# A change to a kernel

A Trainium2 kernel in raw Bass. Each change is traced through the code before it is run; then its result is given, and at the end why.

## The inputs

The reference program's inputs, by name, type and shape:

~~~text
x: float32 [2, 64, 64, 128]
L0_conv_w_qkv: float32 [128, 384]
L0_conv_pos_emb_h: float32 [127, 32]
L0_conv_pos_emb_w: float32 [127, 32]
L1_conv_w_in: float32 [128, 512]
L1_conv_conv_w: float32 [3, 3, 1, 256]
L1_conv_conv_b: float32 [256]
L1_conv_w_xproj: float32 [256, 40]
L1_conv_w_dt: float32 [8, 256]
L1_conv_b_dt: float32 [256]
L1_conv_A_log: float32 [256, 16]
L1_conv_D_param: float32 [256]
L1_conv_ln_w: float32 [256]
L1_conv_ln_b: float32 [256]
L1_conv_w_out: float32 [256, 128]
L2_attn_w_query: float32 [128, 128]
L2_attn_w_key: float32 [128, 128]
L2_attn_w_value: float32 [128, 128]
L2_ffn_sigma: float32 [16]
L2_ffn_phi: float32 [4096, 16]
L2_ffn_M_u: float32 [4, 3, 128, 128]
L2_ffn_M_phi_plus: float32 [4, 16, 128, 128]
L2_ffn_M_phi_minus: float32 [4, 16, 128, 128]
L2_ffn_log_weights: float32 [4]
L2_ffn_gumbel: float32 [4]
L3_attn_Wk: float32 [8, 64, 128]
L3_attn_Wq: float32 [8, 64, 128]
L3_attn_Wv: float32 [8, 128, 128]
L3_ffn_router_w: float32 [128, 8]
L3_ffn_router_b: float32 [8]
L3_ffn_expert_w: float32 [8, 128, 128]
L3_ffn_expert_b: float32 [8, 128]
~~~

## The kernel

This version passes the check below. Parts that the changes do not touch are left out, as marked.

~~~python
from contextlib import ExitStack
import concourse.bass as bass
from concourse import mybir
F32 = mybir.dt.float32
F32R = mybir.dt.float32r
ALU = mybir.AluOpType
ACT = mybir.ActivationFunctionType
AX = mybir.AxisListType
P = 128
BATCH = 2
SIDE = 64
L = SIDE * SIDE
TOK = BATCH * L
TW = 512
NT = TOK // TW
NTB = L // TW
KT = L // P
class Mem:
    def __init__(self, nc, stage):
        self.nc, self.stage, self.stack, self.blocks, self.held = nc, stage, ExitStack(), ExitStack(), []
# ... lines 21 to 32 left out
    def sb(self, name, shape, dtype=F32):
        return self.stack.enter_context(self.nc.sbuf_tensor(f"{self.stage}_{name}", shape, dtype))
    def ps(self, name, shape, dtype=F32):
        return self.stack.enter_context(self.nc.psum_tensor(f"{self.stage}_ps_{name}", shape, dtype))
    def sem(self, name):
        self.held.append(self.stack.enter_context(self.nc.semaphore(f"{self.stage}_sem_{name}")))
        return self.held[-1]
    def block(self):
        return self.blocks.enter_context(self.nc.Block())
class Chain:
    def __init__(self, eng, sem):
        self.eng, self.sem, self.n = eng, sem, 0
    def step(self, ins):
        self.n += 1
        ins.then_inc(self.sem, 1)
    def done(self):
        self.eng.wait_ge(self.sem, self.n)
    def link(self, ins):
        self.step(ins)
        self.done()
def group_norm(nc, stage, x, xn, group_mean, eps, addend=None, x_sum=None):
    with Mem(nc, stage) as m:
        xs = m.sb("x", [P, TOK])
        more = m.sb("addend", [P, TOK]) if addend is not None else None
        xo = m.sb("xn", [P, TOK])
        added, sum_stored = m.sem("added"), m.sem("sum_stored")
# ... lines 59 to 64 left out
        var = m.sb("variance", [P, BATCH, 1])
        std = m.sb("deviation", [P, BATCH, 1])
        rstd = m.sb("reciprocal", [P, BATCH, 1])
        gps = m.ps("sums", [P, BATCH, 2])
        loaded, weights = m.sem("loaded"), m.sem("weights")
        own, moments, sums, variance, deviation = (m.sem(n) for n in ("own", "moments", "sums", "variance", "deviation"))
        normed, stored = m.sem("normed"), m.sem("stored")
# ... lines 72 to 126 left out
    LOT = 4
    LOTS, COLS = NT // LOT, LOT * TW // P
    with Mem(nc, stage) as m:
        xs, xc, sq = m.sb("x", [P, TOK]), m.sb("centred", [P, TOK]), m.sb("square", [P, TOK])
        cm, ident = m.sb("channel_mean", [P, P]), m.sb("ident", [P, P])
        epst = m.sb("eps", [P, 1])
        std, rstd = m.sb("deviation", [P, LOTS, COLS]), m.sb("reciprocal", [P, LOTS, COLS])
        mean_ps, var_ps, wide_ps = m.ps("mean", [P, 2, TW]), m.ps("variance", [P, 2, TW]), m.ps("reciprocal", [P, 2, TW])
        weights, own, loaded = m.sem("weights"), m.sem("own"), [m.sem(f"loaded{q}") for q in range(LOTS)]
        mean, centred, squared, variance, deviation, recip, spread, normed, stored = (
            m.sem(n) for n in ("mean", "centred", "squared", "variance", "deviation", "recip", "spread", "normed", "stored"))
        block = m.block()
        def at(t):
            return slice(t * TW, (t + 1) * TW)
# ... lines 141 to 155 left out
            def take_variance(t):
                q, k = t // LOT, t % LOT
                pe.wait_ge(squared, t + 1)
                if k == 0 and q >= 2:
                    pe.wait_ge(deviation, q - 1)
                for n in range(TW // P):
                    col = k * (TW // P) + n
                    ins = pe.matmul(var_ps[:, q % 2, col:col + 1], sq[:, t * TW + n * P:t * TW + (n + 1) * P], cm[:, 0:1], start=True, stop=True)
                ins.then_inc(variance, 1)
            def spread_out(t):
                q, k = t // LOT, t % LOT
                pe.wait_ge(recip, q + 1)
                if t >= 2:
                    pe.wait_ge(normed, t - 1)
                for n in range(TW // P):
                    col = k * (TW // P) + n
                    ins = pe.matmul(wide_ps[:, t % 2, n * P:(n + 1) * P], rstd[:, q, col:col + 1].to_broadcast((P, P)), ident[:, :], start=True, stop=True)
                ins.then_inc(spread, 1)
# ... lines 174 to 199 left out
            def normalise(t):
                dve.wait_ge(spread, t + 1)
                dve.tensor_tensor(xc[:, at(t)], xc[:, at(t)], wide_ps[:, t % 2, :], ALU.mult).then_inc(normed, 1)
            def invert(q):
                dve.wait_ge(deviation, q + 1)
                dve.reciprocal(rstd[:, q, :], std[:, q, :]).then_inc(recip, 1)
# ... lines 206 to 219 left out
def bias_attention(nc, stage, xn, att, w_heads, emb_h, emb_w, cells_in, ident_in, sums, inverses):
    HEADS, D = 4, 32
    SCALE = 1.0 / float(D) ** 0.5
    QT, KC = TW // P, L // TW
# ... lines 224 to 226 left out
    SLOTS, LAG = 8, 3
# ... lines 228 to 232 left out
    plan = [(0, "q", 0), (0, "q", 1), (1, "q", 2), (2, "q", 3), (2, "q", 4), (3, "q", 5), (4, "q", 6), (4, "q", 7),
            (5, "k", 7), (6, "k", 0), (6, "h", 0), (7, "h", 1), (7, "h", 2), (8, "h", 3), (8, "k", 1), (9, "h", 4), (9, "h", 5),
            (10, "h", 6), (10, "h", 7), (11, "w", 0), (11, "w", 1), (12, "w", 2), (12, "k", 2), (13, "w", 3), (13, "w", 4),
            (14, "w", 5), (15, "w", 6), (15, "w", 7), (16, "k", 3), (18, "k", 4), (22, "k", 5), (26, "k", 6), (27, "v", 0), (KT, "v", 1)]
    jobs = [(kind, t) for _, kind, t in plan]
    place = [(3, 4, 7)[n % 3] if n < 13 else (3, 4, 5, 7)[n % 4] if n < 28 else (5, 7)[n % 2] for n in range(len(plan))]
    number = {job: n for n, job in enumerate(jobs)}
    for kind, t, bank in (("k", 5, 5), ("k", 6, 5), ("v", 0, 7), ("v", 1, 5)):
        place[number[kind, t]] = bank
    before = [max((k for k in range(n) if place[k] == place[n]), default=None) for n in range(len(plan))]
    JOBS, SPLITS = len(jobs), sum(kind != "h" for kind, _ in jobs)
    FIRST_KEYS = (7, 0, 1, 2, 3, 4, 5, 6)
    FIRST_UNITS = {16: 3, 17: 3, 18: 3, 19: 3, 20: 3, 21: 3, 22: 2, 23: 2, 24: 2, 25: 2, 26: 2, 27: 2, 28: 2}
# ... lines 246 to 250 left out
        part = []
# ... lines 252 to 259 left out
    with Mem(nc, stage) as m:
        xs = m.sb("xn", [P, L])
# ... lines 262 to 264 left out
        ident = m.sb("ident", [P, P])
# ... lines 266 to 277 left out
        col, rc, wide = m.sb("sums", [P, QT]), m.sb("inverse", [P, QT]), m.sb("inverse_wide", [D, TW])
        ps = m.ps("all", [P, 8, TW])
        const, parts_ok, tables_ok = m.sem("const"), m.sem("parts_ok"), m.sem("tables_ok")
        image_in, w_in, qm_in, last_in = m.sem("image_in"), m.sem("w_in"), m.sem("qm_in"), m.sem("last_in")
        filled, copied, split = m.sem("filled"), m.sem("copied"), m.sem("split")
        max_filled, max_taken, max_ok = m.sem("max_filled"), m.sem("max_taken"), m.sem("max_ok")
        bias_turned, turned, own, shifted = m.sem("bias_turned"), m.sem("turned"), m.sem("own"), m.sem("shifted")
# ... lines 285 to 288 left out
        sum_out, sum_in, inverse_out, inverse_in, stored = (
            m.sem(n) for n in ("sum_out", "sum_in", "inverse_out", "inverse_in", "stored"))
# ... lines 291 to 347 left out
            def store(row):
                it, j = row // NTB, row % NTB
                b, h = it // HEADS, it % HEADS
                sp.wait_ge(divided, row + 2)
                sp.dma_start(att[h * D:(h + 1) * D, b * L + j * TW:b * L + (j + 1) * TW], o32[:, :]).then_inc(stored, 16)
# ... lines 353 to 592 left out
        def _(dve):
# ... lines 594 to 625 left out
            def invert(row):
                dve.wait_ge(sum_in, 16 * (row + 1))
                if row:
                    dve.wait_ge(inverse_out, 16 * row)
                dve.reciprocal(rc[:, :], col[:, :]).then_inc(inverted, 1)
# ... lines 631 to 636 left out
            def reduce_unit(row, u):
                dve.wait_ge(max_filled, row * UNITS + (u + 1))
                tile, chunk = (u // KC, u % KC) if row % NTB else (u % QT, FIRST_KEYS[u // QT])
                dst = mx64[:, tile, chunk * (TW // SIDE):(chunk + 1) * (TW // SIDE)]
# ... lines 641 to 706 left out
INNER_TILES, STATES, RANK, DIRS = 2, 16, 8, 4
SPAN, STEPS, HALF = 64, 63, 32
SPANS = (L - 1) // STEPS
def scan_order(image, direction):
    part, (step, _), base = list(image.ap[0]), image.ap[1], image.offset
    if direction == 0:
        return image.rearrange("p (a c) -> p a c", c=SIDE)
    if direction == 1:
        return image.rearrange("p (a c) -> p c a", c=SIDE)
# ... lines 716 to 722 stand in the diff
    TILES = TW // P
    PIECE = 2 * TW
    PIECES = L // PIECE
    last = NTB - 1
# ... lines 727 to 733 stand in the diff
        for ct in range(INNER_TILES):
            for t in range(NTB):
                if ct + 1 < INNER_TILES:
                    plan += [("step", b, ct + 1, t)]
                plan += [("orders", b, ct, TILES * t + j) for j in range(TILES)]
    number = {job: n for n, job in enumerate(plan)}
# ... lines 740 to 743 left out
        kind, b, ct, t = job
# ... lines 745 to 748 left out
    act_number = {job: n for n, job in enumerate(job for job in act_jobs if job[0] not in on_dve)}
    def dve_at(i):
        g, t = i // KT, i % KT
        return dve_number["orders", g // INNER_TILES, g % INNER_TILES, t] + 1
# ... lines 753 to 759 stand in the diff
        diag = m.sb("conv_diagonals", [P, INNER_TILES, 9, P])
        padded = m.sb("padded", [P, PADW, PADW])
# ... lines 762 to 764 left out
        one = m.sb("one", [P, 1])
# ... lines 766 to 779 stand in the diff
        def _(sp):
            for dst, src in ((wi, w_in), (cw, conv_w), (cb, conv_b), (bd, b_dt), (wx, w_x), (wd[2 * STATES:, :], w_dt), (ident, ident_in)):
# ... lines 782 to 793 stand in the diff
                sp.wait_ge(act_taken, act_number["bc", b, 0, last] + 1)
                windows = bass.AP(bcs[STATES:2 * STATES, :].tensor, bcs[STATES:2 * STATES, :].offset, [list(bcs[STATES:2 * STATES, :].ap[0]), [STEPS, SPANS], [1, SPAN]])
                sp.dma_start(c_windows[b].rearrange("k (n t) -> n k t", n=STATES), windows).then_inc(bc_stored, 16)
                sp.wait_ge(rows_ok, b + 1)
                for part, table in enumerate((high_rows, low_rows)):
                    sp.dma_start(b_t[part, b].rearrange("(j p) n -> p j n", p=P), table[:, :].bitcast(F32).rearrange("p (j n) -> p j n", n=STATES)).then_inc(rows_stored, 16)
                for ct in range(INNER_TILES):
                    g = b * INNER_TILES + ct
                    for piece in range(PIECES):
                        sp.wait_ge(delta_ok, serial(b, ct, piece, PIECES) + 1)
                        sp.dma_start(delta[g, :, piece * PIECE:(piece + 1) * PIECE], s[:, ct, piece * PIECE:(piece + 1) * PIECE]).then_inc(delta_stored, 16)
                    for j in range(KT):
                        n = g * KT + j
                        sp.wait_ge(rounded, n + 1)
# ... lines 808 to 815 stand in the diff
            sp.wait_ge(delta_stored, 16 * BATCH * INNER_TILES * PIECES)
# ... lines 817 to 819 left out
        def _(pe):
            pe.wait_ge(const, 112)
            pe.wait_ge(diagonals, 18)
            for n, (kind, b, ct, t) in enumerate(plan):
                if n >= 8:
                    before = plan[n - 8]
                    if before[0] in on_dve:
                        pe.wait_ge(dve_taken, dve_number[before] + 1)
# ... lines 828 to 837 stand in the diff
                        src = padded[:, ROWS * t + tap // 3:ROWS * t + tap // 3 + ROWS, tap % 3:tap % 3 + SIDE]
                        ins = pe.matmul(bank.rearrange("p (r c) -> p r c", c=SIDE), diag[:, ct, tap, :], src, start=(tap == 0), stop=(tap == 8))
                elif kind == "bc":
                    pe.wait_ge(act_taken, act_number["conv", b, 1, last] + 1)
                    for k in range(INNER_TILES):
                        ins = pe.matmul(bank[0:2 * STATES + RANK, :], wx[:, k, :], xa[:, k, cols], start=(k == 0), stop=(k == INNER_TILES - 1))
                elif kind == "rows":
                    pe.wait_ge(act_taken, act_number["bc", b, 0, last] + 1)
                    for j in range(KT):
                        ins = pe.transpose(bank[:, j * STATES:(j + 1) * STATES], bcs[0:STATES, j * P:(j + 1) * P], ident[0:STATES, 0:STATES])
                elif kind == "step":
                    pe.wait_ge(act_taken, act_number["bc", b, 0, t] + 1)
# ... lines 850 to 857 left out
        def _(act):
# ... lines 859 to 863 left out
            act.wait_ge(const, 112)
            act.wait_ge(border, 1)
            for kind, b, ct, t in act_jobs:
# ... lines 867 to 871 left out
                else:
                    n = number[kind, b, ct, t]
                    act.wait_ge(filled, n + 1)
                    bank = ps[:, n % 8, :]
                if kind == "inner":
                    if t == 0 and g:
                        act.wait_ge(filled, number["conv", (g - 1) // 2, (g - 1) % 2, PE_CONV - 1] + 1)
# ... lines 879 to 889 stand in the diff
                        act.wait_ge(made, b * INNER_TILES * NTB)
                    act.activation(xa[:, ct, cols], bank, ACT.Silu, bias=cb[:, ct:ct + 1]).then_inc(act_taken, 1)
                elif kind == "bc":
                    if t == 0 and b:
                        act.wait_ge(bc_stored, 16 * b)
                        act.wait_ge(filled, number["step", b - 1, 1, last] + 1)
                    act.activation(bcs[:, cols], bank[0:2 * STATES + RANK, :], ACT.Copy).then_inc(act_taken, 1)
                elif kind == "step":
# ... lines 898 to 903 left out
                    act.activation(e[:, cols], bank, ACT.Abs, bias=bd[:, ct:ct + 1]).then_inc(magnitude, 1)
# ... lines 905 to 918 left out
        def _(dve):
            chain = Chain(dve, own)
# ... lines 921 to 926 left out
            def convolve(b, ct, t):
                k = (b * INNER_TILES + ct - 1) * PE_CONV + t
                dve.wait_ge(act_taken, act_number["inner", b, ct, last] + 1)
                if k >= 2:
                    before = (k - 2) // PE_CONV
                    at = act_number["conv", before // INNER_TILES, before % INNER_TILES, PE_CONV + (k - 2) % PE_CONV]
                    dve.wait_ge(act_taken, at + 1)
                sum_ = cv[:, t % 2, :].rearrange("p (r c) -> p r c", c=SIDE)
                for tap in range(9):
                    src = padded[:, ROWS * t + tap // 3:ROWS * t + tap // 3 + ROWS, tap % 3:tap % 3 + SIDE]
# ... lines 937 to 1002 left out
def mamba_scan(nc, stage, delta, du_t, b_t, c_windows, ys, a_log, steps_in, ident_in):
    GROUPS = BATCH * SPANS * INNER_TILES
    UNITS = GROUPS * DIRS
    X, H, CH, STAT = 3, 12, 3, 3
    PAIRS_PER_IMAGE = (SPANS + 1) // 2
    PAIRS = BATCH * PAIRS_PER_IMAGE
    ROW_SETS = 5
    PER_SPAN = INNER_TILES * DIRS
    BEHIND = 8
    def place(group):
        span, ct = group // INNER_TILES, group % INNER_TILES
# ... lines 1014 to 1017 left out
        first = pair % PAIRS_PER_IMAGE * 2
        return pair // PAIRS_PER_IMAGE, first, min(2, SPANS - first)
    def units_of(pair):
        b, first, count = spans_of(pair)
# ... lines 1022 to 1026 left out
    with Mem(nc, stage) as m:
        dl = m.sb("delta", [P, 2, INNER_TILES, 2 * STEPS])
# ... lines 1029 to 1031 left out
        ones, ident = m.sb("steps", [P, HALF]), m.sb("ident", [P, P])
# ... lines 1033 to 1039 left out
        const, held, exp_a, a_ok, zeroed = (m.sem(n) for n in ("const", "held", "exp_a", "a_ok", "zeroed"))
# ... lines 1041 to 1043 left out
        stored = [m.sem(f"stored{i}") for i in range(2)]
# ... lines 1045 to 1137 left out
        def _(act):
# ... lines 1139 to 1174 left out
            for u in range(UNITS):
# ... lines 1176 to 1182 left out
                at = u - span * PER_SPAN
# ... lines 1184 to 1186 left out
                first, last = units_of(pair)
# ... lines 1188 to 1197 left out
        def _(dve):
# ... lines 1199 to 1202 left out
            for u in range(UNITS):
# ... lines 1204 to 1213 left out
                dve.tensor_tensor_scan(h[:, u % H, :], decay[:, pair % 2, ct, k % 2, :, :].rearrange("p n t -> p (n t)"),
                                       x_ps[:, u % X, :], 0.0, ALU.mult, ALU.add).then_inc(scanned, 1)
        @block.gpsimd
        def _(pool):
            for pair in range(UNITS // 2):
# ... lines 1219 to 1223 left out
                    pool.wait_ge(summed, group - CH + 1)
                pool.wait_ge(scanned, 2 * pair + 2)
# ... lines 1226 to 1354 stand in the diff
    UNITS = QT * KC
    BLOCKS = BATCH * NTB
    JOBS = 3 * NTB
    SLOTS = 8
    with Mem(nc, stage) as m:
        xs = m.sb("xn", [P, L])
        w = m.sb("w", [P, 3, P])
        ident, ones = m.sb("ident", [P, P]), m.sb("ones", [P, P])
        raw_first, first = m.sb("raw_first", [P, P]), m.sb("first", [P, P], F32R)
# ... lines 1364 to 1371 left out
        acc = m.sb("probs_sum", [P, 2, TW])
        inv, res, o = m.sb("inverse", [P, TW]), m.sb("x", [P, 2, TW]), m.sb("out", [P, 2, TW])
        ps = m.ps("all", [P, 8, TW])
        MAX0, OUT0, SUM = 3, 5, 7
        const, first_ok, ones_ok, entered = m.sem("const"), m.sem("first_ok"), m.sem("ones_ok"), m.sem("entered")
        image_in, filled, copied, taken, own = m.sem("image_in"), m.sem("filled"), m.sem("copied"), m.sem("taken"), m.sem("own")
# ... lines 1378 to 1380 left out
        scored, expd, weighed, added = m.sem("scored"), m.sem("expd"), m.sem("weighed"), m.sem("added")
        summed, inverted, scaled, done = m.sem("summed"), m.sem("inverted"), m.sem("scaled"), m.sem("done")
        stored = [m.sem("stored0"), m.sem("stored1")]
# ... lines 1384 to 1407 left out
        def _(pe):
# ... lines 1409 to 1413 left out
            with pe.Fori(0, BATCH) as it:
# ... lines 1415 to 1431 left out
                def max_unit(row, u, head=False):
# ... lines 1433 to 1436 left out
                    at = slice(u // KC * P, (u // KC + 1) * P)
# ... lines 1438 to 1456 left out
                def finish(row, slot):
                    pe.wait_ge(added, row * KT + (KT + SLOTS))
                    pe.wait_ge(inverted, row + 1)
                    pe.matmul(ps[:, SUM, :], ones[:, :], acc[:, slot, :], start=True, stop=True).then_inc(summed, 1)
# ... lines 1461 to 1583 left out
RANGES = 4
CW, FILTER_LEN, U_CHUNKS = 256, 1536, 14
def spectral_prepare(nc, stage, xn, x, y0, u_parts, filters, matrices, phi, m_phi, logits_in, gumbel_in, sigma_in, m_u, ident_in, exchange_in, rank_in):
    TAPS, K = 3, 16
# ... lines 1588 to 1592 left out
        xs = m.sb("xn", [P, BATCH, L + pad])
        y = m.sb("y", [P, TOK])
        ident, mu, mr = m.sb("ident", [P, P]), m.sb("m_u", [P, 4, TAPS * P]), m.sb("m_range", [P, RANGES, TAPS * P])
# ... lines 1596 to 1610 left out
        loaded, padded, own, own_act = m.sem("loaded"), m.sem("padded"), m.sem("own"), m.sem("own_act")
        shifted, expd, rooted = m.sem("shifted"), m.sem("expd"), m.sem("rooted")
        turned, copied, ranged, auto, added, stored = (m.sem(n) for n in ("turned", "copied", "ranged", "auto", "added", "stored"))
# ... lines 1614 to 1811 left out
def spectral(nc, stage, u_parts, filters, matrices, y0, y_out):
    K, HALF = 16, L // 2
# ... lines 1814 to 1823 left out
        at = [0]
# ... lines 1825 to 1854 left out
    SHARED, ADDENDS, ROWS_, LOWS = 4, 12, 12, 16
# ... lines 1856 to 1864 left out
        ps = m.ps("all", [P, BANKS + 2, TW])
# ... lines 1866 to 1868 left out
        convolved, shared_ok, addend_ok, row_ok, high_ok, taken, mixed, added, y_in, stored = (m.sem(n) for n in (
            "convolved", "shared_ok", "addend_ok", "row_ok", "high_ok", "taken", "mixed", "added", "y_in", "stored"))
# ... lines 1871 to 2131 left out
def linear_attention(nc, stage, xn, x, x_out, wk_t, wq, wv_t, ident_in):
    H, KQ = 8, 64
    with Mem(nc, stage) as m:
        xs, res = m.sb("xn", [P, TOK]), m.sb("x", [P, TOK])
        ident, wks, wvs = m.sb("ident", [P, P]), m.sb("wk", [P, H * KQ]), m.sb("wv", [P, H * P])
        wqs = m.sb("wq", [KQ, H, P])
        xt = m.sb("xn_by_token", [P, 4, P])
# ... lines 2139 to 2148 left out
        outed, added, stored = m.sem("outed"), m.sem("added"), m.sem("stored")
# ... lines 2150 to 2219 left out
def experts(nc, stage, xn, x, out, router_w, router_b, expert_w, expert_b, ident_in, rank_in):
    E, BLK = 8, TOK // P
    GROUP = P // E
    with Mem(nc, stage) as m:
        xs, res = m.sb("xn", [P, TOK]), m.sb("x", [P, TOK])
        ident, rw, ew = m.sb("ident", [P, P]), m.sb("router_w", [P, E]), m.sb("expert_w", [P, E * P])
# ... lines 2226 to 2229 left out
        rest, hit, key, gate = (m.sb(n, [P, BLK, E]) for n in ("rest", "hit", "key", "gate"))
        top1, top2, best, tot, inv = (m.sb(n, [P, BLK, 1]) for n in ("top1", "top2", "best", "total", "inverse"))
        acc, half_sum = m.sb("acc", [P, 4, P]), m.sb("even_experts", [P, 2, P])
# ... lines 2233 to 2235 left out
        loaded, own = m.sem("loaded"), m.sem("own")
        logits, gated, shifted, expd, mixed, turned, accd, turned_ok = (
# ... lines 2238 to 2240 left out
        gates = gate[:, :, :].rearrange("p t e -> p (t e)")
# ... lines 2242 to 2283 left out
        def _(dve):
# ... lines 2285 to 2314 left out
            for t in range(BLK):
# ... lines 2316 to 2322 left out
                for e in range(1, E):
                    part = odd if e % 2 else even
                    dve.wait_ge(summed, steps + e)
                    dve.scalar_tensor_tensor(part, ex_ps[:, t % 2, e * P:(e + 1) * P], gate[:, t, e:e + 1], part, ALU.mult, ALU.add).then_inc(summed, 1)
                dve.wait_ge(summed, steps + E + 1)
                dve.tensor_tensor(odd, odd, even, ALU.add).then_inc(accd, 1)
def block_layers(nc, a, out):
    def dram(name, *shape):
        return nc.dram_tensor(name, shape, F32, kind="Internal").ap()
    def act_map(name):
        return dram(name, P, TOK)
    xn0, att = act_map("xn0"), act_map("att")
    group_norm(nc, "gn0", a["x"], xn0, a["group_mean"], 1e-5)
    bias_attention(nc, "l0", xn0, att, a["w_heads"], a["emb_h"], a["emb_w"], a["cells"], a["ident"],
# ... lines 2337 to 2352 stand in the diff
    layer_norm(nc, "ln3", x3, xn3, a["channel_mean"], a["ident"], 1e-5)
    y0, x4, u_parts = act_map("y0"), act_map("x4"), dram("u_parts", 2, BATCH, P, U_CHUNKS, 2, CW)
    filters, matrices = dram("filters", 2, 4, 32, FILTER_LEN), dram("matrices", 16, P, RANGES * 4 * P)
    spectral_prepare(nc, "s1", xn3, x3, y0, u_parts, filters, matrices, a["phi"], a["m_phi"], a["log_weights"], a["gumbel"],
                     a["sigma"], a["m_u"], a["ident"], a["exchange"], a["rank4"])
# ... lines 2358 to 2363 left out
def layout(i):
# ... lines 2365 to 2371 left out
    def tiles(v):
        return v.reshape(INNER_TILES, P, -1).transpose(1, 0, 2)
# ... lines 2374 to 2376 left out
    w_x, filters = i["L1_conv_w_xproj"], i["L2_ffn_phi"].T
    first = np.zeros((P, P), np.float32)
    first[0] = 1
    return {
# ... lines 2381 to 2383 left out
        "inner_mean": np.full((P, P), 1 / (INNER_TILES * P), np.float32),
        "ident": eye, "exchange": eye[::-1], "first": first,
        "cells": np.concatenate([np.zeros((32, L), np.float32), near, near, np.tile(side, (1, SIDE))], 0),
# ... lines 2387 to 2393 stand in the diff
        "w_query": i["L2_attn_w_query"], "w_key": i["L2_attn_w_key"], "w_value": i["L2_attn_w_value"],
        "log_weights": rows(i["L2_ffn_log_weights"]), "gumbel": rows(i["L2_ffn_gumbel"]), "sigma": rows(i["L2_ffn_sigma"]),
        "m_u": i["L2_ffn_M_u"].transpose(2, 0, 1, 3).reshape(P, 4, 3 * P),
        "phi": np.concatenate([np.zeros((32, CW), np.float32), np.concatenate([filters[:, 0::2], filters[:, 1::2]], 0)], 1),
        "m_phi": np.stack([i["L2_ffn_M_phi_plus"], i["L2_ffn_M_phi_minus"]]).transpose(2, 3, 0, 1, 4).reshape(16 * P, 8 * P),
# ... lines 2399 to 2414 left out
~~~

## The check

Each version is built for the chip and then run in the instruction-level simulator with its race detector on. The run must end, and the outputs must be finite and agree with the reference within bounds. A version can fail by a data race, a semaphore race, a deadlock, NaN or inf, wrong values, a read of memory that it has not written, or a refusal by the build. The simulator fills memory that was never written with NaN and refuses most reads of bytes that still belong to an earlier tile.

## Change 1, to the kernel above

~~~diff
--- before.py
+++ after.py
@@ -716,7 +716,7 @@
     last = base + (L - 1) * step
     strides = (SIDE, 1) if direction == 2 else (1, SIDE)
     return bass.AP(image.tensor, last, [part] + [[-s * step, SIDE] for s in strides])
-def mamba_prepare(nc, stage, xn, gates, u_img, delta, du_t, b_t, c_windows, w_in, conv_w, conv_b, w_x, w_dt, b_dt, ident_in):
+def mamba_prepare(nc, stage, xn, u_img, delta, du_t, b_t, c_windows, w_in, conv_w, conv_b, w_x, w_dt, b_dt, ident_in):
     PADW = SIDE + 2
     ROWS = TW // SIDE
     PE_CONV = NTB // 2
@@ -727,7 +727,7 @@
     plan = []
     for b in range(BATCH):
         for ct in range(INNER_TILES):
-            plan += [(kind, b, ct, t) for kind in ("inner", "gate") for t in range(NTB)]
+            plan += [(kind, b, ct, t) for kind in ("inner",) for t in range(NTB)]
             plan += [("conv", b, ct, t) for t in range(PE_CONV)]
         plan += [("bc", b, 0, t) for t in range(NTB)] + [("rows", b, 0, 0)]
         plan += [("step", b, 0, t) for t in range(NTB)]
@@ -753,7 +753,7 @@
     def serial(b, ct, t, count):
         return (b * INNER_TILES + ct) * count + t
     with Mem(nc, stage) as m:
-        xs, wi = m.sb("xn", [P, L]), m.sb("w_in", [P, 4 * P])
+        xs, wi = m.sb("xn", [P, L]), m.sb("w_in", [P, INNER_TILES * P])
         cw, cb, bd = m.sb("conv_w", [P, INNER_TILES, 9]), m.sb("conv_b", [P, INNER_TILES]), m.sb("b_dt", [P, INNER_TILES])
         wx, ident = m.sb("w_x", [P, INNER_TILES, 2 * STATES + RANK]), m.sb("ident", [P, P])
         wd = m.sb("w_dt", [2 * STATES + RANK, INNER_TILES * P])
@@ -766,14 +766,12 @@
         high_rows, low_rows = m.sb("b_rows_high", [P, TW], F32R), m.sb("b_rows_low", [P, TW], F32R)
         du = m.sb("delta_u", [P, 2, DIRS, TW])
         high, low = m.sb("delta_u_high", [P, 4, TW], F32R), m.sb("delta_u_low", [P, 4, TW], F32R)
-        gs = m.sb("gate", [P, 4, TW])
         cv = m.sb("convolution", [P, 2, TW])
         ps = m.ps("all", [P, 8, TW])
         names = ("const", "image_in", "border", "filled", "act_taken", "dve_taken", "own", "diagonals", "magnitude", "expd", "corrected",
                  "logged", "delta_ok", "bc_stored", "rows_ok", "rows_stored", "u_stored", "convolved", "steps", "made", "rounded", "delta_stored")
         (const, image_in, border, filled, act_taken, dve_taken, own, diagonals, magnitude, expd, corrected,
          logged, delta_ok, bc_stored, rows_ok, rows_stored, u_stored, convolved, steps, made, rounded, delta_stored) = (m.sem(n) for n in names)
-        gate_stored = [m.sem(f"gate_stored{i}") for i in range(4)]
         high_stored, low_stored = [m.sem(f"high_stored{i}") for i in range(4)], [m.sem(f"low_stored{i}") for i in range(4)]
         block = m.block()
         @block.sync
@@ -782,12 +780,8 @@
                 sp.dma_start(dst[:], src).then_inc(const, 16)
             for b in range(BATCH):
                 if b:
-                    sp.wait_ge(filled, number["gate", b - 1, 1, last] + 1)
+                    sp.wait_ge(filled, number["inner", b - 1, 1, last] + 1)
                 sp.dma_start(xs[:, :], xn[:, b * L:(b + 1) * L]).then_inc(image_in, 16)
-                for ct in range(INNER_TILES):
-                    for t in range(NTB):
-                        sp.wait_ge(act_taken, act_number["gate", b, ct, t] + 1)
-                        sp.dma_start(gates[b, ct, :, t * TW:(t + 1) * TW], gs[:, t % 4, :]).then_inc(gate_stored[t % 4], 16)
                 for ct in range(INNER_TILES):
                     sp.wait_ge(act_taken, act_number["conv", b, ct, last] + 1)
                     sp.dma_start(u_img[b, ct], xa[:, ct, :]).then_inc(u_stored, 16)
@@ -808,8 +802,6 @@
                         sp.dma_start(du_t[0, g, j * P:(j + 1) * P, :], high[:, n % 4, :].bitcast(F32)).then_inc(high_stored[n % 4], 16)
                         sp.wait_ge(dve_taken, dve_number["orders", b, ct, j] + 1)
                         sp.dma_start(du_t[1, g, j * P:(j + 1) * P, :], low[:, n % 4, :].bitcast(F32)).then_inc(low_stored[n % 4], 16)
-            for q in gate_stored:
-                sp.wait_ge(q, 16 * NTB * BATCH * INNER_TILES // 4)
             for q in high_stored + low_stored:
                 sp.wait_ge(q, 16 * BATCH * INNER_TILES * KT // 4)
             sp.wait_ge(u_stored, 16 * BATCH * INNER_TILES)
@@ -828,10 +820,9 @@
                     else:
                         pe.wait_ge(act_taken, act_number[before] + 1)
                 cols, bank = slice(t * TW, (t + 1) * TW), ps[:, n % 8, :]
-                if kind in ("inner", "gate"):
+                if kind == "inner":
                     pe.wait_ge(image_in, 16 * (b + 1))
-                    w0 = (0 if kind == "inner" else INNER_TILES * P) + ct * P
-                    ins = pe.matmul(bank, wi[:, w0:w0 + P], xs[:, cols], start=True, stop=True)
+                    ins = pe.matmul(bank, wi[:, ct * P:(ct + 1) * P], xs[:, cols], start=True, stop=True)
                 elif kind == "conv":
                     pe.wait_ge(act_taken, act_number["inner", b, ct, last] + 1)
                     for tap in range(9):
@@ -879,11 +870,6 @@
                         act.wait_ge(convolved, g * PE_CONV)
                     act.activation(padded[:, 1 + ROWS * t:1 + ROWS * (t + 1), 1:1 + SIDE],
                                    bank.rearrange("p (r c) -> p r c", c=SIDE), ACT.Copy).then_inc(act_taken, 1)
-                elif kind == "gate":
-                    uses = g * NTB // 4 + t // 4
-                    if uses:
-                        act.wait_ge(gate_stored[t % 4], 16 * uses)
-                    act.activation(gs[:, t % 4, :], bank, ACT.Silu).then_inc(act_taken, 1)
                 elif kind == "conv":
                     if t == 0 and ct == 0 and b:
                         act.wait_ge(u_stored, 16 * b * INNER_TILES)
@@ -1226,129 +1212,236 @@
                 pool.tensor_tensor(ch[:, group % CH, 2 * pair % DIRS:2 * pair % DIRS + 2, :, :].rearrange("p d n t -> p d (n t)"),
                                    h[:, 2 * pair % H:2 * pair % H + 2, :],
                                    c[:, span % 2, :].rearrange("p (d t) -> p d t", d=1).to_broadcast((P, 2, STATES * SPAN)), ALU.mult).then_inc(weighed, 1)
-def mamba_finish(nc, stage, x, x_out, ys, u_img, gates, d_param, ln_w, ln_b, w_out, inner_mean, eps):
+def mamba_finish(nc, stage, x, x_out, ys, u_img, xn, w_gate, d_param, ln_w, ln_b, w_out, inner_mean, ident_in, eps):
+    LOT = 4
+    LOTS, COLS = NT // LOT, LOT * TW // P
+    LAG = LOT + 2
+    PARTS = DIRS + 1
+    RING = 3
+    ADDS = PARTS - 1
     with Mem(nc, stage) as m:
-        yd, acc = m.sb("direction", [P, 2, L]), m.sb("acc", [P, INNER_TILES, L])
-        xs = m.sb("x", [P, L])
-        gs = m.sb("gate", [P, 2, INNER_TILES, TW])
+        acc = m.sb("acc", [P, BATCH, INNER_TILES, L])
+        part = m.sb("direction", [P, RING, L])
+        gs = m.sb("gate", [P, INNER_TILES, L])
+        xt, xg, xo = m.sb("x", [P, 2, TW]), m.sb("xn", [P, 2, TW]), m.sb("x_out", [P, 3, TW])
         sq = m.sb("square", [P, 2, INNER_TILES, TW])
         dp, d4 = m.sb("d", [P, INNER_TILES]), m.sb("four_d", [P, INNER_TILES])
         lw, lb, wo = m.sb("ln_w", [P, INNER_TILES]), m.sb("ln_b", [P, INNER_TILES]), m.sb("w_out", [P, INNER_TILES, P])
-        mean, epst = m.sb("inner_mean", [P, P]), m.sb("eps", [P, 1])
-        std, rstd = m.sb("deviation", [P, 2, TW]), m.sb("reciprocal", [P, 2, TW])
-        mean_ps, var_ps, out_ps = m.ps("mean", [P, 2, TW]), m.ps("variance", [P, 2, TW]), m.ps("out", [P, 2, TW])
-        const, x_in, own, eps_ok = m.sem("const"), m.sem("x_in"), m.sem("own"), m.sem("eps_ok")
-        part_in, part_used = [m.sem("part_in0"), m.sem("part_in1")], m.sem("part_used")
-        gate_in = [m.sem("gate_in0"), m.sem("gate_in1")]
-        combined, meaned, centred, squared, varied, rooted, gated, outed, added, stored = (m.sem(n) for n in (
-            "combined", "meaned", "centred", "squared", "varied", "rooted", "gated", "outed", "added", "stored"))
+        wg = m.sb("w_gate", [P, INNER_TILES * P])
+        mean, ident, epst = m.sb("inner_mean", [P, P]), m.sb("ident", [P, P]), m.sb("eps", [P, 1])
+        std, rstd = m.sb("deviation", [P, LOTS, COLS]), m.sb("reciprocal", [P, LOTS, COLS])
+        mean_ps, var_ps, wide_ps = m.ps("mean", [P, 2, TW]), m.ps("variance", [P, 2, TW // 2]), m.ps("reciprocal", [P, 2, TW])
+        out_ps, gate_ps = m.ps("out", [P, 1, TW]), m.ps("gate", [P, 2, TW])
+        const, own, eps_ok = m.sem("const"), m.sem("own"), m.sem("eps_ok")
+        first_in = [m.sem(f"first_in{g}") for g in range(BATCH * INNER_TILES)]
+        part_in = [m.sem(f"part_in{i}") for i in range(RING)]
+        xg_in, x_in, x_stored = [m.sem(f"xg_in{i}") for i in range(2)], [m.sem(f"x_in{i}") for i in range(2)], [m.sem(f"x_stored{i}") for i in range(3)]
+        combined, gate_filled, gate_ok, meaned, centred, squared, varied, rooted, recip, spread, gated, outed, added = (m.sem(n) for n in (
+            "combined", "gate_filled", "gate_ok", "meaned", "centred", "squared", "varied", "rooted", "recip", "spread", "gated", "outed", "added"))
         block = m.block()
-        PARTS = DIRS + 1
+        def at(t):
+            return slice(t * TW, (t + 1) * TW)
         @block.sync
         def _(sp):
-            for dst, src in ((dp, d_param), (lw, ln_w), (lb, ln_b), (wo, w_out), (mean, inner_mean)):
+            for dst, src in ((wg, w_gate), (ident, ident_in), (dp, d_param), (lw, ln_w), (lb, ln_b), (wo, w_out), (mean, inner_mean)):
                 sp.dma_start(dst[:], src).then_inc(const, 16)
-            for b in range(BATCH):
-                for ct in range(INNER_TILES):
-                    g = b * INNER_TILES + ct
-                    for d in range(PARTS):
-                        k = g * PARTS + d
-                        if k >= 2:
-                            sp.wait_ge(part_used, k - 1)
-                        src = u_img[b, ct] if d == DIRS else ys[g, d]
-                        sp.dma_start(yd[:, k % 2, :], src).then_inc(part_in[k % 2], 16)
-                if b:
-                    sp.wait_ge(stored, 16 * b)
-                sp.dma_start(xs[:, :], x[:, b * L:(b + 1) * L]).then_inc(x_in, 16)
-                for t in range(NTB):
-                    n = b * NTB + t
-                    if n >= 2:
-                        sp.wait_ge(gated, (n - 1) * INNER_TILES)
-                    sp.dma_start(gs[:, n % 2, :, :], gates[b, :, :, t * TW:(t + 1) * TW].rearrange("c p t -> p c t")).then_inc(gate_in[n % 2], 16)
-                sp.wait_ge(added, NTB * (b + 1))
-                sp.dma_start(x_out[:, b * L:(b + 1) * L], xs[:, :]).then_inc(stored, 16)
-            sp.wait_ge(stored, 16 * BATCH)
+            def load_parts(b, ct):
+                g = b * INNER_TILES + ct
+                sp.dma_start(acc[:, b, ct, :], ys[g, 0]).then_inc(first_in[g], 16)
+                for d in range(1, PARTS):
+                    k = g * ADDS + d - 1
+                    if k >= RING:
+                        sp.wait_ge(combined, k - RING + 1)
+                    sp.dma_start(part[:, k % RING, :], u_img[b, ct] if d == DIRS else ys[g, d]).then_inc(part_in[k % RING], 16)
+            def load_for_gate(n):
+                if n >= 2:
+                    sp.wait_ge(gate_filled, INNER_TILES * (n - 1))
+                sp.dma_start(xg[:, n % 2, :], xn[:, at(n)]).then_inc(xg_in[n % 2], 16)
+            def load_x(n):
+                if n >= 2:
+                    sp.wait_ge(added, n - 1)
+                sp.dma_start(xt[:, n % 2, :], x[:, at(n)]).then_inc(x_in[n % 2], 16)
+            def store(n):
+                sp.wait_ge(added, n + 1)
+                sp.dma_start(x_out[:, at(n)], xo[:, n % 3, :]).then_inc(x_stored[n % 3], 16)
+            load_for_gate(0)
+            load_for_gate(1)
+            for ct in range(INNER_TILES):
+                load_parts(0, ct)
+            for n in range(2, NTB):
+                load_for_gate(n)
+            load_x(0)
+            load_x(1)
+            for ct in range(INNER_TILES):
+                load_parts(1, ct)
+            for n in range(NTB):
+                store(n)
+                load_x(n + 2)
+                load_for_gate(NTB + n)
+            for n in range(NTB, NT):
+                store(n)
+                if n + 2 < NT:
+                    load_x(n + 2)
+            for i, q in enumerate(x_stored):
+                sp.wait_ge(q, 16 * len(range(i, NT, 3)))
         @block.tensor
         def _(pe):
-            pe.wait_ge(const, 80)
+            def make_gate(n):
+                pe.wait_ge(xg_in[n % 2], 16 * (n // 2 + 1))
+                for ct in range(INNER_TILES):
+                    k = n * INNER_TILES + ct
+                    if k >= 2:
+                        pe.wait_ge(gate_ok, k - 1)
+                    pe.matmul(gate_ps[:, k % 2, :], wg[:, ct * P:(ct + 1) * P], xg[:, n % 2, :], start=True, stop=True).then_inc(gate_filled, 1)
+            def take_mean(n):
+                b, t = n // NTB, n % NTB
+                if n >= 2:
+                    pe.wait_ge(centred, (n - 1) * INNER_TILES)
+                for ct in range(INNER_TILES):
+                    ins = pe.matmul(mean_ps[:, n % 2, :], mean[:, :], acc[:, b, ct, at(t)], start=(ct == 0), stop=(ct == INNER_TILES - 1))
+                ins.then_inc(meaned, 1)
+            def take_variance(n):
+                q, k = n // LOT, n % LOT
+                pe.wait_ge(squared, (n + 1) * INNER_TILES)
+                if k == 0 and q >= 2:
+                    pe.wait_ge(rooted, q - 1)
+                for j in range(TW // P):
+                    col = k * (TW // P) + j
+                    for ct in range(INNER_TILES):
+                        ins = pe.matmul(var_ps[:, q % 2, col:col + 1], sq[:, n % 2, ct, j * P:(j + 1) * P], mean[:, 0:1], start=(ct == 0), stop=(ct == INNER_TILES - 1))
+                ins.then_inc(varied, 1)
+            def spread_out(n):
+                q, k = n // LOT, n % LOT
+                pe.wait_ge(recip, q + 1)
+                if n >= 2:
+                    pe.wait_ge(gated, (n - 1) * INNER_TILES)
+                for j in range(TW // P):
+                    col = k * (TW // P) + j
+                    ins = pe.matmul(wide_ps[:, n % 2, j * P:(j + 1) * P], rstd[:, q, col:col + 1].to_broadcast((P, P)), ident[:, :], start=True, stop=True)
+                ins.then_inc(spread, 1)
+            def project(n):
+                b, t = n // NTB, n % NTB
+                pe.wait_ge(gated, (n + 1) * INNER_TILES)
+                if n >= 1:
+                    pe.wait_ge(added, n)
+                for ct in range(INNER_TILES):
+                    ins = pe.matmul(out_ps[:, 0, :], wo[:, ct, :], acc[:, b, ct, at(t)], start=(ct == 0), stop=(ct == INNER_TILES - 1))
+                ins.then_inc(outed, 1)
+            pe.wait_ge(const, 112)
+            for n in range(NTB):
+                make_gate(n)
             for b in range(BATCH):
-                pe.wait_ge(combined, INNER_TILES * (b + 1))
-                for t in range(NTB):
-                    n = b * NTB + t
-                    cols = slice(t * TW, (t + 1) * TW)
-                    if n >= 2:
-                        pe.wait_ge(centred, (n - 1) * INNER_TILES)
-                    for ct in range(INNER_TILES):
-                        ins = pe.matmul(mean_ps[:, n % 2, :], mean[:, :], acc[:, ct, cols], start=(ct == 0), stop=(ct == INNER_TILES - 1))
-                    ins.then_inc(meaned, 1)
-                    pe.wait_ge(squared, (n + 1) * INNER_TILES)
-                    if n >= 2:
-                        pe.wait_ge(rooted, n - 1)
-                    for ct in range(INNER_TILES):
-                        ins = pe.matmul(var_ps[:, n % 2, :], mean[:, :], sq[:, n % 2, ct, :], start=(ct == 0), stop=(ct == INNER_TILES - 1))
-                    ins.then_inc(varied, 1)
-                    pe.wait_ge(gated, (n + 1) * INNER_TILES)
-                    if n >= 2:
-                        pe.wait_ge(added, n - 1)
-                    for ct in range(INNER_TILES):
-                        ins = pe.matmul(out_ps[:, n % 2, :], wo[:, ct, :], acc[:, ct, cols], start=(ct == 0), stop=(ct == INNER_TILES - 1))
-                    ins.then_inc(outed, 1)
+                pe.wait_ge(combined, (b + 1) * INNER_TILES * ADDS)
+                first = b * NTB
+                for n in range(first, first + NTB):
+                    take_mean(n)
+                    if n > first:
+                        take_variance(n - 1)
+                    if n >= first + LAG:
+                        spread_out(n - LAG)
+                        if n > first + LAG:
+                            project(n - LAG - 1)
+                take_variance(first + NTB - 1)
+                for n in range(first + NTB - LAG, first + NTB):
+                    spread_out(n)
+                    project(n - 1)
+                    if b == 0 and n - 1 - first >= 0:
+                        make_gate(NTB + n - 1 - first)
+                project(first + NTB - 1)
+                if b == 0:
+                    for n in range(NTB):
+                        if n < NTB - LAG - 1 or n == NTB - 1:
+                            make_gate(NTB + n)
         @block.scalar
         def _(act):
+            def take_gate(n):
+                b, t = n // NTB, n % NTB
+                for ct in range(INNER_TILES):
+                    act.wait_ge(gate_filled, n * INNER_TILES + ct + 1)
+                    if b:
+                        act.wait_ge(gated, (n - NTB + 1) * INNER_TILES)
+                    act.activation(gs[:, ct, at(t)], gate_ps[:, (n * INNER_TILES + ct) % 2, :], ACT.Silu).then_inc(gate_ok, 1)
             act.wait_ge(eps_ok, 1)
-            for n in range(NT):
-                t = n % NTB
-                if n >= 2:
-                    act.wait_ge(varied, n - 1)
-                for ct in range(INNER_TILES):
-                    act.wait_ge(centred, n * INNER_TILES + ct + 1)
-                    act.activation(sq[:, n % 2, ct, :], acc[:, ct, t * TW:(t + 1) * TW], ACT.Square).then_inc(squared, 1)
-                act.wait_ge(varied, n + 1)
-                act.activation(std[:, n % 2, :], var_ps[:, n % 2, :], ACT.Sqrt, bias=epst[:, :]).then_inc(rooted, 1)
+            for b in range(BATCH):
+                for n in range(b * NTB, (b + 1) * NTB):
+                    take_gate(n)
+                for n in range(b * NTB, (b + 1) * NTB):
+                    t = n % NTB
+                    if n >= 2:
+                        act.wait_ge(varied, n - 1)
+                    for ct in range(INNER_TILES):
+                        act.wait_ge(centred, n * INNER_TILES + ct + 1)
+                        act.activation(sq[:, n % 2, ct, :], acc[:, b, ct, at(t)], ACT.Square).then_inc(squared, 1)
+                    if n % LOT == LOT - 1:
+                        q = n // LOT
+                        act.wait_ge(varied, n + 1)
+                        act.activation(std[:, q, :], var_ps[:, q % 2, 0:COLS], ACT.Sqrt, bias=epst[:, :]).then_inc(rooted, 1)
         @block.vector
         def _(dve):
-            chain = Chain(dve, own)
+            def add_part(k):
+                g, d = k // ADDS, k % ADDS + 1
+                b, ct = g // INNER_TILES, g % INNER_TILES
+                if d == 1:
+                    dve.wait_ge(first_in[g], 16)
+                else:
+                    dve.wait_ge(combined, k)
+                dve.wait_ge(part_in[k % RING], 16 * (k // RING + 1))
+                image = acc[:, b, ct, :].rearrange("p (a c) -> p a c", c=SIDE)
+                src = part[:, k % RING, :]
+                if d < DIRS:
+                    dve.tensor_tensor(image, image, scan_order(src, d), ALU.add).then_inc(combined, 1)
+                else:
+                    dve.scalar_tensor_tensor(acc[:, b, ct, :], src, d4[:, ct:ct + 1], acc[:, b, ct, :], ALU.mult, ALU.add).then_inc(combined, 1)
+            def centre(n):
+                b, t = n // NTB, n % NTB
+                dve.wait_ge(meaned, n + 1)
+                for ct in range(INNER_TILES):
+                    v = acc[:, b, ct, at(t)]
+                    dve.tensor_tensor(v, v, mean_ps[:, n % 2, :], ALU.subtract).then_inc(centred, 1)
+            def invert(q):
+                dve.wait_ge(rooted, q + 1)
+                dve.reciprocal(rstd[:, q, :], std[:, q, :]).then_inc(recip, 1)
+            def normalise(n):
+                b, t = n // NTB, n % NTB
+                dve.wait_ge(spread, n + 1)
+                dve.wait_ge(squared, (n + 1) * INNER_TILES)
+                for ct in range(INNER_TILES):
+                    v = acc[:, b, ct, at(t)]
+                    dve.scalar_tensor_tensor(v, v, lw[:, ct:ct + 1], wide_ps[:, n % 2, :], ALU.mult, ALU.mult).then_inc(own, 1)
+                for ct in range(INNER_TILES):
+                    v = acc[:, b, ct, at(t)]
+                    dve.wait_ge(own, 1 + n * INNER_TILES + ct + 1)
+                    dve.wait_ge(gate_ok, n * INNER_TILES + ct + 1)
+                    dve.scalar_tensor_tensor(v, v, lb[:, ct:ct + 1], gs[:, ct, at(t)], ALU.add, ALU.mult).then_inc(gated, 1)
+            def finish(n):
+                dve.wait_ge(outed, n + 1)
+                dve.wait_ge(x_in[n % 2], 16 * (n // 2 + 1))
+                if n >= 3:
+                    dve.wait_ge(x_stored[n % 3], 16 * (n // 3))
+                dve.tensor_tensor(xo[:, n % 3, :], out_ps[:, 0, :], xt[:, n % 2, :], ALU.add).then_inc(added, 1)
             dve.memset(epst[:, :], eps).then_inc(eps_ok, 1)
-            dve.wait_ge(const, 80)
-            chain.link(dve.tensor_scalar(d4[:, :], dp[:, :], float(DIRS), None, ALU.mult))
+            dve.wait_ge(const, 112)
+            dve.tensor_scalar(d4[:, :], dp[:, :], float(DIRS), None, ALU.mult).then_inc(own, 1)
+            dve.wait_ge(own, 1)
+            for k in range(INNER_TILES * ADDS):
+                add_part(k)
             for b in range(BATCH):
-                for ct in range(INNER_TILES):
-                    g = b * INNER_TILES + ct
-                    image = acc[:, ct, :].rearrange("p (a c) -> p a c", c=SIDE)
-                    for d in range(PARTS):
-                        k = g * PARTS + d
-                        if d == 0 and b:
-                            dve.wait_ge(outed, NTB * b)
-                        dve.wait_ge(part_in[k % 2], 16 * (k // 2 + 1))
-                        part = yd[:, k % 2, :]
-                        if d == 0:
-                            ins = dve.tensor_copy(acc[:, ct, :], part)
-                        elif d < DIRS:
-                            ins = dve.tensor_tensor(image, image, scan_order(part, d), ALU.add)
-                        else:
-                            ins = dve.scalar_tensor_tensor(acc[:, ct, :], part, d4[:, ct:ct + 1], acc[:, ct, :], ALU.mult, ALU.add)
-                        ins.then_inc(part_used, 1)
-                        dve.wait_ge(part_used, k + 1)
-                    dve.sem_inc(combined, 1)
-                for t in range(NTB):
-                    n = b * NTB + t
-                    cols = slice(t * TW, (t + 1) * TW)
-                    dve.wait_ge(meaned, n + 1)
-                    for ct in range(INNER_TILES):
-                        dve.tensor_tensor(acc[:, ct, cols], acc[:, ct, cols], mean_ps[:, n % 2, :], ALU.subtract).then_inc(centred, 1)
-                    dve.wait_ge(rooted, n + 1)
-                    chain.link(dve.reciprocal(rstd[:, n % 2, :], std[:, n % 2, :]))
-                    dve.wait_ge(squared, (n + 1) * INNER_TILES)
-                    for ct in range(INNER_TILES):
-                        v = acc[:, ct, cols]
-                        chain.link(dve.scalar_tensor_tensor(v, v, lw[:, ct:ct + 1], rstd[:, n % 2, :], ALU.mult, ALU.mult))
-                        if ct == 0:
-                            dve.wait_ge(gate_in[n % 2], 16 * (n // 2 + 1))
-                        dve.scalar_tensor_tensor(v, v, lb[:, ct:ct + 1], gs[:, n % 2, ct, :], ALU.add, ALU.mult).then_inc(gated, 1)
-                    dve.wait_ge(outed, n + 1)
-                    if t == 0:
-                        dve.wait_ge(x_in, 16 * (b + 1))
-                    dve.tensor_tensor(xs[:, cols], out_ps[:, n % 2, :], xs[:, cols], ALU.add).then_inc(added, 1)
+                first = b * NTB
+                for n in range(first, first + NTB):
+                    centre(n)
+                    if b == 0:
+                        add_part(INNER_TILES * ADDS + n)
+                    if n % LOT == 1 and n > first + LOT:
+                        invert(n // LOT - 1)
+                    if n >= first + LAG:
+                        normalise(n - LAG)
+                        if n > first + LAG:
+                            finish(n - LAG - 1)
+                invert((first + NTB) // LOT - 1)
+                for n in range(first + NTB - LAG, first + NTB):
+                    normalise(n)
+                    finish(n - 1)
+                finish(first + NTB - 1)
 def full_attention(nc, stage, xn, x, x_out, wq, wk, wv, ident_in, first_in):
     SCALE = float(P) ** -0.5
     QT, KC = TW // P, L // TW
@@ -2337,16 +2430,16 @@
                    dram("sums", 1, TW), dram("inverses", 1, TW))
     x1, xn1, x2 = act_map("x1"), act_map("xn1"), act_map("x2")
     group_norm(nc, "gn1", a["x"], xn1, a["group_mean"], 1e-5, addend=att, x_sum=x1)
-    gates, u_img = dram("gates", BATCH, INNER_TILES, P, L), dram("u_img", BATCH, INNER_TILES, P, L)
+    u_img = dram("u_img", BATCH, INNER_TILES, P, L)
     delta = dram("delta", BATCH * INNER_TILES, P, L)
     du_t = dram("du_t", 2, BATCH * INNER_TILES, L, DIRS * P)
     b_t, c_windows = dram("b_t", 2, BATCH, L, STATES), dram("c_windows", BATCH, SPANS, STATES * SPAN)
     ys = dram("ys", BATCH * INNER_TILES, DIRS, P, L)
-    mamba_prepare(nc, "m1", xn1, gates, u_img, delta, du_t, b_t, c_windows, a["w_in"], a["conv_w"],
+    mamba_prepare(nc, "m1", xn1, u_img, delta, du_t, b_t, c_windows, a["w_in"], a["conv_w"],
                   a["conv_b"], a["w_x"], a["w_dt"], a["b_dt"], a["ident"])
     mamba_scan(nc, "m2", delta, du_t, b_t, c_windows, ys, a["a_log"], a["steps"], a["ident"])
-    mamba_finish(nc, "m3", x1, x2, ys, u_img, gates, a["d_param"], a["ln_w"], a["ln_b"], a["w_out"],
-                 a["inner_mean"], 1e-5)
+    mamba_finish(nc, "m3", x1, x2, ys, u_img, xn1, a["w_gate"], a["d_param"], a["ln_w"], a["ln_b"], a["w_out"],
+                 a["inner_mean"], a["ident"], 1e-5)
     xn2, x3, xn3 = act_map("xn2"), act_map("x3"), act_map("xn3")
     layer_norm(nc, "ln2", x2, xn2, a["channel_mean"], a["ident"], 1e-5)
     full_attention(nc, "l2", xn2, x2, x3, a["w_query"], a["w_key"], a["w_value"], a["ident"], a["first"])
@@ -2387,7 +2480,7 @@
         "steps": np.tile(e32, (4, 1)),
         "rank4": rows(np.arange(4, 0, -1).astype(np.float32)), "rank8": rows(np.arange(8, 0, -1).astype(np.float32)),
         "w_heads": np.concatenate(heads, 0), "emb_h": np.tile(i["L0_conv_pos_emb_h"].T, (4, 1)), "emb_w": np.tile(i["L0_conv_pos_emb_w"].T, (4, 1)),
-        "w_in": i["L1_conv_w_in"], "conv_w": tiles(i["L1_conv_conv_w"].reshape(9, 2 * P).T), "conv_b": i["L1_conv_conv_b"].reshape(2, P).T,
+        "w_in": i["L1_conv_w_in"][:, :2 * P], "w_gate": i["L1_conv_w_in"][:, 2 * P:], "conv_w": tiles(i["L1_conv_conv_w"].reshape(9, 2 * P).T), "conv_b": i["L1_conv_conv_b"].reshape(2, P).T,
         "w_x": tiles(np.concatenate([w_x[:, 8:40], w_x[:, :8]], 1)), "w_dt": i["L1_conv_w_dt"],
         "b_dt": i["L1_conv_b_dt"].reshape(2, P).T, "a_log": tiles(i["L1_conv_A_log"]), "d_param": i["L1_conv_D_param"].reshape(2, P).T,
         "ln_w": i["L1_conv_ln_w"].reshape(2, P).T, "ln_b": i["L1_conv_ln_b"].reshape(2, P).T, "w_out": tiles(i["L1_conv_w_out"]),
~~~

### Trace

1. The hunks, in order.
   - `mamba_prepare` loses its `gates` argument; the plan keeps only `("inner",)`; `wi` shrinks to 2*P columns; the buffer `gs`, the semaphores `gate_stored`, their DMAs, waits and ACT branch go; the `xs` reload waits on `inner` instead of `gate`.
   - `mamba_finish` is rewritten: `acc` holds both images, `part` is a ring of 3, `gs` holds a whole image of gates computed here from `xn` and `w_gate`, the variance is one column per 128 tokens in lots of 4, `var_ps` is `[P, 2, TW // 2]`, `out_ps` one bank, `gate_ps` two. New semaphores include `gate_filled`, `gate_ok`, `recip` and `spread`, plus rings for loads and stores.
   - `block_layers` and `layout` pass `xn1`, `w_gate` and `ident`, and split `w_in`.

2. Prepare. Does the removed gate block take a needed wait with it? `xs` is read only by "inner" matmuls in the printed branches, and the reload waits for `number["inner", b - 1, 1, last] + 1`, the last such read. `wi[:, ct * P:(ct + 1) * P]` reaches column 256 = INNER_TILES * P, and `w_in` is now `[:, :2 * P]`. Seven constants still give 112. `gs` has no remaining printed reader. The construction of `act_jobs` is left out, so nothing is claimed of it. Nothing printed fails here.

3. Space in finish. `acc` 65536 B, `part` 49152, `gs` 32768, `xt`, `xg`, `xo` 14336, `sq` 8192 and a few KiB of constants come to about 174 KB a partition, well under about 208 KiB. PSUM: mean 4 KiB, variance 2, reciprocal 4, out 2, gate 4 make 16 KiB, exactly eight banks.

4. `var_ps` puts both lots into one bank. Can PE write lot q+1 while ACT reads lot q? ACT issues the Sqrt at n = 4q+3 and only afterwards the squares of n = 4q+4. PE's `take_variance(4q+4)` waits `squared >= (4q+5)*2`, which needs those later squares. The Trainium skill's page on PSUM calls the ScalarE queue strict FIFO, so the Sqrt has read the bank by then. Each column's two matmuls run back to back with start on the first, so no open group loses its bits to another. The bank is shared safely.

5. Part loads. With ADDS = 4, image 0 uses k = 0..7. `load_parts` waits `combined >= k - 2`; DVE runs `add_part(0..7)` at once, and each needs only `first_in[g]` or `combined >= k` and `part_in[k % 3]`. For image 1, k = 11 waits `combined >= 9`, met by `add_part(8)` after `centre(0)`; k = 15 waits 13, met by `add_part(12)` after `centre(4)`. DVE waits on no later SP load before that. `load_x(0)` and `load_x(1)` precede these loads, so `finish(0)` at n = 7 has its `x_in`. This order runs through.

6. First gates. PE runs `make_gate(0..7)`. For gate n, `k = n * 2 + ct`, with `pe.wait_ge(gate_ok, k - 1)` once k >= 2. ACT runs `take_gate(0..7)`, each wait being `gate_filled >= n*2 + ct + 1`. k = 2 waits `gate_ok >= 1`, set by ACT after `gate_filled >= 1`; k = 15 waits 14. After eight gates both semaphores end at 16. ACT then does the squares of n = 0..7 and two Sqrts. Its next gate is `take_gate(8)`, in the b = 1 pass.

7. PE for b = 0. n = 0..5 take means and variances; n = 6 adds `spread_out(0)`; n = 7 adds `spread_out(1)` and `project(0)`; then `take_variance(7)`. `spread_out(0)` needs `recip >= 1`. DVE's `invert(0)` is at n = 5 after `centre(5)`, which needs `take_mean(5)`, already issued; `rooted >= 1` needs `varied >= 4`, from `take_variance(3)` at PE's n = 4. `project(0)` needs `gated >= 2`, from `normalise(0)`. This part advances.

8. Now the tail, `for n in range(first + NTB - LAG, first + NTB)`: first = 0, NTB = 8, and LAG = LOT + 2 = 6, so n = 2..7. In what order do the second image's gates come? At n = 2 PE runs `spread_out(2)`, `project(1)`, and then, since `n - 1 - first` = 1 >= 0, `make_gate(NTB + n - 1 - first)` = `make_gate(9)`. The trips n = 3..7 give gates 10, 11, 12, 13, 14. Only after `project(7)` does the loop `if n < NTB - LAG - 1 or n == NTB - 1` run: n < 1 gives `make_gate(8)`, and n = 7 gives `make_gate(15)`. So PE's order is 9, 10, ..., 14, 8, 15, while ACT takes 8, 9, 10, ... in order.

9. Does a count close this? In `make_gate(9)`, ct = 0: k = 18, and the wait is `gate_ok >= 17`. `gate_ok` is incremented only in `take_gate`, and stands at 16 after gates 0..7. The 17th comes from `take_gate(8)`, ct = 0, which first waits `gate_filled >= 8*2 + 0 + 1` = 17. `gate_filled` is incremented only by `make_gate` and stands at 16; the 17th increment would be that of `make_gate(9)` itself. PE waits for ACT's 17th gate, ACT for PE's 17th matmul. PE's stream is in order, so `make_gate(8)` cannot come earlier. The earlier wait there, `xg_in[1] >= 16 * 5`, needs `load_for_gate(9)`, issued after `store(1)`; whether it is met does not matter, because the next wait never is.

10. Does the rest stop with it? SP's `load_for_gate(10)` waits `gate_filled >= 18`, so SP stops there too. DVE's `normalise(3)` waits `spread >= 4`, from a `spread_out(3)` that PE has not reached. Nothing depends on timing or on data.

11. Is anything met before it? `finish` writes `xo[:, n % 3, :]` and `project(n)` waits `added >= n` before refilling the single `out_ps` bank. `normalise` waits `squared` before overwriting `acc`, and its second pass waits on `own` counts 1 + 2n + ct + 1. `gate_ps` slots alternate by `k % 2`, guarded by `gate_ok`. The `scan_order` operand is a slice of the same form as before. No race or illegal operand shows on the printed lines, so the forecast is a hang: PE halts in `make_gate(9)` on `gate_ok >= 17` while ACT halts in `take_gate(8)` on `gate_filled >= 17`, on every schedule.

Verdict before the run: it deadlocks (chance of passing: 3 in 100).

### Result

The version deadlocked.

~~~text
DeadlockException: Deadlock detected!
simulate(): machine quiescent with 13 timeline(s) still parked — deadlock:
  Core 0: PE waits for ACT, ACT waits for PE.
  The program has branches, so an instruction said to be still to come may never run.
  Core 0: PE is stuck at I-50086 (Matmult, kernel.py:1295): m3_sem_gate_ok (Sem230) is 16 and must be >= 17. ACT I-50436 (Activation, kernel.py:1363) would add 1, but comes 2 instructions after I-50435, where ACT is stuck; 15 more instructions would add to it.
  Core 0: ACT is stuck at I-50435 (EventSemaphore, just before kernel.py:1363): m3_sem_gate_filled (Sem229) is 16 and must be >= 17. PE I-50086 (Matmult, kernel.py:1295) would add 1, but PE is stuck at it; 15 more instructions would add to it.
  Core 0: DVE is stuck at I-50645 (EventSemaphore, just before kernel.py:1410): m3_sem_spread (Sem237) is 3 and must be >= 4. PE I-50094 (Matmult, kernel.py:1320) would add 1, but comes 6 instructions after I-50086, where PE is stuck; 12 more instructions would add to it.
  Core 0: SP is stuck at I-49859 (DMACopy, kernel.py:1266): m3_sem_added (Sem240) is 2 and must be >= 3. DVE I-50656 (TensorTensor, kernel.py:1421) would add 1, but comes 8 instructions after I-50645, where DVE is stuck; 13 more instructions would add to it.
  Core 0: PL is stuck at I-50870 (EventSemaphore): barrier_Pool_Activation_PE_DVE_SP_gather (Sem96) is 0 and must be >= 4. SP I-50867 (Drain, just before kernel.py:31) would add 1, b
~~~

## Trying a fix

Steps 8 and 9 found it: PE holds `gate_ok` at 16 against 17, and ACT holds `gate_filled` at 16 against 17. PE must issue gates in ACT's order, 8 to 15, each no earlier than its own load permits; the later timelines only follow.

~~~diff
--- before.py
+++ after.py
@@ -1346,11 +1346,10 @@
                     spread_out(n)
                     project(n - 1)
-                    if b == 0 and n - 1 - first >= 0:
-                        make_gate(NTB + n - 1 - first)
+                    if b == 0:
+                        make_gate(n + LAG)
                 project(first + NTB - 1)
                 if b == 0:
-                    for n in range(NTB):
-                        if n < NTB - LAG - 1 or n == NTB - 1:
-                            make_gate(NTB + n)
+                    for n in range(NTB + LAG, NT):
+                        make_gate(n)
         @block.scalar
         def _(act):
~~~

The tail now issues gates 8 to 13, then 14 and 15 after `project(7)`. Gate 8 + j needs `store(j)`, whose projection PE has already issued, and slot counts match ACT's order. `load_for_gate(10)` needs `gate_filled >= 18`, met at n = 2. No space or semaphore is added. The second image's schedule and all output values remain unproved by the failed run, a smaller risk than the certain cycle removed. Chance of passing: 90 in 100.

The patched version passed the check.

The pass confirms that the patched order runs to the end with outputs within bounds and no race reported; the patched version was not run on a chip. The patch cures the fault and keeps the rewrite. Its cost is that gates 9 to 14 follow one more projection than in the failing version. Moving gate 8 out of the last loop to just before the tail, and leaving the tail's `make_gate` line as it was, would be another way, not tested. The two edits in the hunk were tested only together.

## Why change 1 failed

The rule is the code's own: `gate_filled` and `gate_ok` are bare counts that do not say which gate was made, so PE must make the gates in the order in which ACT takes them. Before the change `mamba_finish` had no such pair: it loaded finished gates by DMA, each slot under its own `gate_in` semaphore, and `mamba_prepare` made them from `plan`, with ACT waiting for each job by its number in that list.

A chip would be harmed too: the waits are in the program, and the Trainium skill's page on debugging hangs lists an unsatisfiable set of semaphore waits as a cause.

The trace in hindsight. Steps 8 and 9 decided it, and both hold.

Step 10 is false in "SP's `load_for_gate(10)` waits `gate_filled >= 18`, so SP stops there too". `store(2)` precedes that load and waits `added >= 3`. Only `project(0)` and `project(1)` were issued, so `added` stays at 2, and SP stops in `store(2)`, as the message shows. The DVE half of the step, `spread >= 4`, is right.

The patched version keeps the shared `var_ps` bank, the part ring and the single `out_ps` bank, and it passed, so the simulator does not object to those in steps 4, 5 and 11. Step 2 left `act_jobs` open because its lines are left out; the pass shows no fault there.

To carry over. When a rewrite interleaves a producer's steps into another loop while plain counting semaphores guard the ring, list the producer's index order and the consumer's side by side; the first index out of order can leave each waiting for the other's next count.
